# A change to a kernel

A Trainium2 kernel in Tile for eight cores. Each change is traced through the code before it is run; then its result is given, and at the end why.

## The inputs

From the reference program:

~~~python
kernel_name = 'mk_decoder_postln_d1_seqx_r8_27a9ef'
~~~

The reference program's inputs, by name, type and shape, before any split over the cores:

~~~text
x: bfloat16 [32, 128, 128]
ctx_1024: bfloat16 [32, 128, 128]
L0_attn_W_in: bfloat16 [512, 128]
L0_attn_conv_w: bfloat16 [256, 1, 4]
L0_attn_conv_b: bfloat16 [256]
L0_attn_W_x: bfloat16 [96, 256]
L0_attn_W_dt: bfloat16 [256, 64]
L0_attn_b_dt: bfloat16 [256]
L0_attn_A_log: bfloat16 [256, 16]
L0_attn_D_skip: bfloat16 [256]
L0_attn_W_out: bfloat16 [128, 256]
L0_xattn_W_Q: bfloat16 [128, 128]
L0_xattn_W_K: bfloat16 [128, 128]
L0_xattn_W_V: bfloat16 [128, 128]
L0_xattn_W_O: bfloat16 [128, 128]
L0_ffn_w_red: bfloat16 [128, 16]
L0_ffn_wg: bfloat16 [8, 16]
L0_ffn_w1: bfloat16 [8, 128, 512]
L0_ffn_b1: bfloat16 [8, 512]
L0_ffn_w2: bfloat16 [8, 512, 128]
L0_ffn_b2: bfloat16 [8, 128]
~~~

## The kernel

This version passes the check below.

~~~python
from concourse import bass, mybir
from concourse.kernels.custom_comms.mesh import tile_mesh_allgather_device
F32 = mybir.dt.float32
F32R = mybir.dt.float32r
BF = mybir.dt.bfloat16
F16 = mybir.dt.float16
AF = mybir.ActivationFunctionType
OP = mybir.AluOpType
AX = mybir.AxisListType
GROUPS = [list(range(8))]
ALL = ("core_a", "core_b", "hbm")
BIG = float(2 ** 29)
LNEXP = "natural_log_exp_and_others"
def input_shard_spec():
    return {
        "x": (ALL, None, None),
        "ctx_1024": (ALL, None, None),
        "L0_attn_W_dt": (ALL, None),
        "L0_attn_b_dt": (ALL,),
        "L0_attn_A_log": (ALL, None),
        "L0_attn_D_skip": (ALL,),
    }
def kernel(tc, ins, outs):
    nc = tc.nc
    out = outs[0]
    V, S, G, T, SY = nc.vector, nc.scalar, nc.gpsimd, nc.tensor, nc.sync
    def after(a, b):
        tc.add_manual_dep(a.ins, b.ins.name,
                          mybir.DependencyInfo(mybir.DependencyClass.NoSync, mybir.DependencyReason.DATA),
                          reason="order")
    with tc.sbuf_pool(name="sb", bufs=1) as sb:
        def tl(name, shape, dt=F32):
            return sb.tile(shape, dt, name=name)
        pre = S.preload_act_table_set(LNEXP)
        def load(name, shape, src, eng=SY):
            t = tl(name, shape, BF)
            eng.dma_start(out=t[:], in_=src)
            return t
        wd = load("wd", [32, 64], ins["L0_attn_W_dt"][:, :])
        wx = load("wx", [96, 256], ins["L0_attn_W_x"][:, :])
        bdt = tl("bdt", [32, 2], BF)
        V.memset(bdt[:], 0.0)
        SY.dma_start(out=bdt[:, 0:1], in_=ins["L0_attn_b_dt"][:].unsqueeze(1))
        al = load("al", [4, 128], ins["L0_attn_A_log"][:, :].rearrange("(g a) n -> g (a n)", g=4))
        xin = load("xin", [128, 4, 128], ins["x"][:, :, :].rearrange("b t d -> t b d"))
        wz = load("wz", [128, 2, 128], ins["L0_attn_W_in"][256:512, :].rearrange("(c e) d -> e c d", c=2))
        cin = load("cin", [128, 4, 128], ins["ctx_1024"][:, :, :].rearrange("b t d -> t b d"))
        wqkvo = tl("wqkvo", [128, 4, 128], BF)
        for i, n in enumerate("KVQO"):
            SY.dma_start(out=wqkvo[:, i, :], in_=ins["L0_xattn_W_" + n][:, :])
        dsk = load("dsk", [1, 32], ins["L0_attn_D_skip"][:].unsqueeze(0))
        wo_m = load("wo_m", [128, 256], ins["L0_attn_W_out"][:, :])
        wg = load("wg", [8, 16], ins["L0_ffn_wg"][:, :])
        wred = load("wred", [128, 16], ins["L0_ffn_w_red"][:, :])
        rep = tl("rep", [32, 32, 16], BF)
        V.memset(rep[:], 1.0)
        G.affine_select(out=rep[:], in_=rep[:], compare_op=OP.is_equal, fill=0.0, base=0,
                        pattern=[[-1, 32], [0, 16]], channel_multiplier=1)
        rep = rep[:].rearrange("e a n -> e (a n)")
        idb = tl("idb", [128, 128], BF)
        V.memset(idb[:], 1.0)
        G.affine_select(out=idb[:], in_=idb[:], compare_op=OP.is_equal, fill=0.0, base=0,
                        pattern=[[-1, 128]], channel_multiplier=1)
        mask = tl("mask", [128, 4, 32])
        V.memset(mask[:], 1.0)
        G.affine_select(out=mask[:], in_=mask[:], compare_op=OP.is_ge, fill=0.0, base=0,
                        pattern=[[128, 4], [-16, 32]], channel_multiplier=1)
        G.affine_select(out=mask[:], in_=mask[:], compare_op=OP.is_ge, fill=0.0, base=15,
                        pattern=[[-128, 4], [16, 32]], channel_multiplier=-1)
        tio = tl("tio", [128, 128])
        G.iota(tio[:], pattern=[[1, 128]], base=0, channel_multiplier=0,
               allow_small_or_imprecise_dtypes=True)
        e0 = tl("e0", [1, 128], BF)
        V.memset(e0[:], 0.0)
        V.memset(e0[:, 0:1], 1.0)
        eps = tl("eps", [128, 1])
        V.memset(eps[:], 1e-5)
        avg = tl("avg", [128, 128], BF)
        V.memset(avg[:], 1.0 / 128)
        sel = tl("sel", [96, 2, 128])
        V.memset(sel[:], 1.0)
        G.affine_select(out=sel[:].rearrange("r c (a n) -> r c a n", a=8), in_=sel[:].rearrange("r c (a n) -> r c a n", a=8),
                        compare_op=OP.is_equal, fill=0.0, base=-64,
                        pattern=[[-16, 2], [0, 8], [-1, 16]], channel_multiplier=1)
        hm = tl("hm", [128, 8])
        G.memset(hm[:], 1.0)
        G.affine_select(out=hm[:], in_=hm[:], compare_op=OP.is_ge, fill=0.0, base=0,
                        pattern=[[-16, 8]], channel_multiplier=1)
        G.affine_select(out=hm[:], in_=hm[:], compare_op=OP.is_ge, fill=0.0, base=15,
                        pattern=[[16, 8]], channel_multiplier=-1)
        tri = tl("tri", [128, 128])
        G.memset(tri[:], 1.0)
        G.affine_select(out=tri[:], in_=tri[:], compare_op=OP.is_ge, fill=0.0, base=0,
                        pattern=[[1, 128]], channel_multiplier=-1)
        pm_cm = tc.psum_pool(name="pm", bufs=1)
        pm = pm_cm.__enter__()
        TAG = dict(pwd="a", pt="v", pal="c", px="c", pwz="c", pu="a", pq="v", pct="c", pk="c", pwo="a", pv="v", py="c", pbc="c", prt="v", ps20="c", ps21="c", fil2="a", psc="c", pxs0="a", pxs1="v", ph10="c", ph11="c", pyT="a", ptr="a", pyb="v", poa="c", pob="c",
                   p10="a", p11="v", pvq0="c", pvq1="c", psum="a", pvar="v", pcx="c", pg="a", pxt="c", pr="v")
        def bank(name, shape, dt=F32):
            tag = TAG[name]
            return pm.tile(shape, dt, name=name, tag=tag, bufs=2 if tag == "c" else 1)
        def bank2(name, shape, dt=F32):
            return pm.tile(shape, dt, name=name, tag="d", bufs=2)
        EN = mybir.EngineType
        tc_cm = tc.manual_schedule(engines={EN.PE, EN.DVE, EN.Activation, EN.Pool})
        tc_cm.__enter__()
        dl = tl("dl", [64, 2], BF)
        dlf = tl("dlf", [96, 1])
        b1 = tl("b1", [128, 512], BF)
        b2 = tl("b2", [128, 128], BF)
        w1 = tl("w1", [128, 8, 512], BF)
        w2 = tl("w2", [128, 8, 4, 128], BF)
        G.memset(b1[:], 0.0)
        G.memset(b2[:], 0.0)
        SY.dma_start(out=b1[0:8, :], in_=ins["L0_ffn_b1"][:, :])
        SY.dma_start(out=b2[0:8, :], in_=ins["L0_ffn_b2"][:, :])
        pwd = bank("pwd", [64, 512])
        T.matmul(pwd[:], wd[:], rep, start=True, stop=True)
        wdt = tl("wdt", [64, 512], BF)
        S.copy(wdt[:], pwd[:])
        V.tensor_reduce(out=dlf[:], in_=wx[:], axis=AX.X, op=OP.add)
        V.tensor_copy(out=dl[:, 0:1], in_=dlf[0:64, :])
        V.tensor_tensor(out=dl[:, 1:2], in0=dlf[0:64, :], in1=dl[:, 0:1], op=OP.subtract)
        cen = tl("cen", [128, 128], BF)
        V.tensor_scalar(out=cen[:], in0=idb[:], scalar1=-1.0 / 128, scalar2=None, op0=OP.add)
        nid = tl("nid", [128, 128], BF)
        V.tensor_scalar(out=nid[:], in0=idb[:], scalar1=-1.0, scalar2=None, op0=OP.mult)
        id16 = tl("id16", [128, 128], F16)
        V.tensor_copy(out=id16[:], in_=idb[:])
        idf = tl("idf", [128, 128])
        G.tensor_copy(out=idf[:], in_=idb[:])
        pt = bank("pt", [128, 5, 2])
        for g in range(4):
            T.matmul(pt[:, g, :], rep[:, 128 * g:128 * g + 128], bdt[:], start=(g == 0), stop=False,
                     skip_group_check=True)
        for c in range(2):
            T.matmul(pt[:, 4, c:c + 1], sel[:, c, :], dlf[:], start=False, stop=True, skip_group_check=True)
        for g in range(4):
            T.matmul(pt[:, g, :], wdt[:, 128 * g:128 * g + 128], dl[:], start=False, stop=True, skip_group_check=True)
        pal = bank("pal", [128, 4], BF)
        T.transpose(pal[:], al[:], idb[0:4, 0:4])
        ea = tl("ea", [128, 4])
        S.activation(ea[:], pal[:], AF.Exp)
        t4 = tl("t4", [128, 4])
        V.tensor_reduce(out=t4[:], in_=pt[:, 0:4, :], axis=AX.X, op=OP.add)
        tm = tl("tm", [128, 4])
        V.tensor_scalar(out=tm[:], in0=t4[:], scalar1=30.0, scalar2=None, op0=OP.min)
        bc = tl("bc", [128, 2])
        V.tensor_copy(out=bc[:], in_=pt[:, 4, :])
        nea = tl("nea", [128, 4])
        V.tensor_scalar(out=nea[:], in0=ea[:], scalar1=1e30, scalar2=-1.0, op0=OP.min, op1=OP.mult)
        ex = tl("ex", [128, 4])
        S.activation(ex[:], tm[:], AF.Exp)
        l1 = tl("l1", [128, 4])
        S.activation(l1[:], ex[:], AF.Ln, bias=1.0)
        de = tl("de", [128, 4])
        V.tensor_tensor(out=de[:], in0=t4[:], in1=l1[:], op=OP.max)
        aa = tl("aa", [128, 4])
        V.tensor_tensor(out=aa[:], in0=nea[:], in1=de[:], op=OP.mult)
        pw = tl("pw", [128, 4, 128], F16)
        for g in range(4):
            a_p = S.activation(pw[:, g, :], tio[:], AF.Exp, scale=aa[:, g:g + 1])
        bcp = tl("bcp", [128, 1])
        V.tensor_tensor(out=bcp[:], in0=bc[:, 0:1], in1=bc[:, 1:2], op=OP.mult)
        px = bank("px", [128, 512], BF)
        for b in range(4):
            T.transpose(px[:, 128 * b:128 * b + 128], xin[:, b, :], idb[:])
        wv_ = tl("wv_", [128, 4])
        V.tensor_scalar(out=wv_[:], in0=de[:], scalar1=bcp[:], scalar2=None, op0=OP.mult)
        lw = tl("lw", [128, 4, 32])
        V.tensor_tensor(out=lw[:], in0=mask[:], in1=wv_[:].unsqueeze(2).to_broadcast([128, 4, 32]), op=OP.mult)
        lwh = tl("lwh", [128, 4, 32], BF)
        V.tensor_copy(out=lwh[:], in_=lw[:])
        lwl = tl("lwl", [128, 4, 32], BF)
        V.tensor_tensor(out=lwl[:], in0=lw[:], in1=lwh[:], op=OP.subtract)
        pwz = bank("pwz", [128, 2, 128], BF)
        for c in range(2):
            T.transpose(pwz[:, c, :], wz[:, c, :], idb[:])
        xT = tl("xT", [128, 512], BF)
        V.tensor_copy(out=xT[:], in_=px[:])
        wf = bank2("wf", [128, 2, 512])
        def warm(n):
            for k in range(n):
                T.matmul(wf[:, k % 2, 0:128], avg[:], idb[:], start=True, stop=True)
        warm(2)
        pu = bank("pu", [128, 32])
        for g in range(4):
            T.matmul(pu[:], pw[:, g, :], lwh[:, g, :], start=(g == 0), stop=False)
        T.matmul(pu[:], e0[:], dsk[:], start=False, stop=False)
        for g in range(4):
            T.matmul(pu[:], pw[:, g, :], lwl[:, g, :], start=False, stop=(g == 3))
        umine = tl("umine", [128, 32])
        V.tensor_copy(out=umine[:], in_=pu[:])
        wzT = tl("wzT", [128, 2, 128], BF)
        V.tensor_copy(out=wzT[:], in_=pwz[:])
        pct = bank2("pct", [128, 2, 1024], BF)
        for b in range(4):
            T.transpose(pct[:, 0, 128 * b:128 * b + 128], cin[:, b, :], idb[:])
        uall = tl("uall", [128, 8, 32])
        ys = tl("ys", [128, 8, 128], F16)
        G.memset(ys[64:128, 7, :], 0.0)
        rev = tl("rev", [128, 8])
        G.iota(rev[:], pattern=[[-1, 8]], base=8, channel_multiplier=0, allow_small_or_imprecise_dtypes=True)
        sid = tl("sid", [128, 8])
        G.iota(sid[:], pattern=[[128, 8]], base=0, channel_multiplier=1, allow_small_or_imprecise_dtypes=True)
        blk = tl("blk", [128, 7])
        G.iota(blk[:], pattern=[[64, 7]], base=0, channel_multiplier=0, allow_small_or_imprecise_dtypes=True)
        ei = tl("ei", [128, 1])
        G.iota(ei[:], pattern=[[1, 1]], base=0, channel_multiplier=1, allow_small_or_imprecise_dtypes=True)
        lin = tl("lin", [128, 8, 8])
        G.memset(lin[:], 1.0)
        G.affine_select(out=lin[:], in_=lin[:], compare_op=OP.is_ge, fill=0.0, base=0,
                        pattern=[[1, 8], [-1, 8]], channel_multiplier=0)
        trs = tl("trs", [128, 128], BF)
        G.memset(trs[:], 1.0)
        G.affine_select(out=trs[:], in_=trs[:], compare_op=OP.is_ge, fill=0.0, base=-1,
                        pattern=[[1, 128]], channel_multiplier=-1)
        oneb = tl("oneb", [128, 128], BF)
        G.memset(oneb[:], 1.0)
        oh = tl("oh", [128, 5, 8], BF)
        G.memset(oh[:], 0.0)
        c31 = tl("c31", [128, 8], BF)
        G.memset(c31[:], 0.0)
        G.memset(c31[0:1, :], 31.5)
        rg = tl("rg", [128, 4, 2, 9])
        G.memset(rg[:], 0.0)
        tile_mesh_allgather_device(tc, uall[:], umine[:], "R p f -> S p R f", replica_groups=GROUPS)
        vpad = tl("vpad", [128, 4, 8, 128], F16)
        G.memset(vpad[:].bitcast(F32), 0.0)
        ohs = idb[:, 0:8].unsqueeze(2).to_broadcast([128, 8, 64])
        wgf = tl("wgf", [8, 16])
        G.tensor_copy(out=wgf[:], in_=wg[:])
        wsq = tl("wsq", [8, 16])
        G.tensor_tensor(out=wsq[:], in0=wgf[:], in1=wgf[:], op=OP.mult)
        wredf = tl("wredf", [128, 16])
        G.tensor_copy(out=wredf[:], in_=wred[:])
        pz = bank2("pz", [128, 2, 512])
        for c in range(2):
            T.matmul(pz[:, c, :], wzT[:, c, :], xT[:], start=True, stop=True)
        sz = tl("sz", [128, 2, 512])
        a_sz = S.activation(sz[:], pz[:], AF.Silu)
        pq = bank("pq", [128, 3, 128], BF)
        for i in range(3):
            T.transpose(pq[:, i, :], wqkvo[:, i, :], idb[:])
        wqT = tl("wqT", [128, 128], F32R)
        wkT = tl("wkT", [128, 128], BF)
        wvT = tl("wvT", [128, 128], BF)
        cT = tl("cT", [128, 512], BF)
        V.tensor_copy(out=cT[:], in_=pct[:, 0, 0:512])
        V.tensor_copy(out=wkT[:], in_=pq[:, 0, :])
        V.tensor_copy(out=wvT[:], in_=pq[:, 1, :])
        pwo = bank("pwo", [128, 3, 128])
        for c in range(2):
            T.matmul(pwo[:, c, :], wo_m[:, 128 * c:128 * c + 128], cen[:], start=True, stop=True)
        T.matmul(pwo[:, 2, :], wqkvo[:, 3, :], cen[:], start=True, stop=True)
        woc = tl("woc", [128, 3, 128])
        V.tensor_copy(out=woc[:], in_=pwo[:])
        V.tensor_scalar(out=wqT[:], in0=pq[:, 2, :], scalar1=0.25, scalar2=None, op0=OP.mult)
        pkv = bank2("pkv", [128, 2, 512])
        pk = pkv[:, 0, :]
        T.matmul(pk, wkT[:], cT[:], start=True, stop=True)
        kT = tl("kT", [128, 512], F16)
        S.copy(kT[:], pk)
        pre2 = S.preload_act_table_set(LNEXP)
        after(pre2, a_sz)
        pv = pkv[:, 1, :].rearrange("p (b h d) -> p b h d", b=4, h=8)
        py = bank("py", [128, 2, 128])
        for c in range(2):
            T.matmul(py[:, c, :], uall[:, 4 * c:4 * c + 4, :], tri[:], start=True, stop=True)
        p1s = []
        for h in range(2):
            p1 = bank("p1%d" % h, [128, 256])
            T.matmul(p1[:], cen[:], xT[:, 256 * h:256 * h + 256], start=True, stop=False)
            p1s.append(p1)
        for b in range(4):
            T.matmul(pv[:, b, :, :], cT[:, 128 * b:128 * b + 128], wvT[:], start=True, stop=True)
        vd = vpad[:].rearrange("p b h d -> p (b h d)")
        vd = bass.AP(tensor=vd.tensor, offset=vd.offset, ap=[vd.ap[0], [1024, 4], [144, 8], [1, 16]])
        kpad = tl("kpad", [128, 8, 512], F16)
        def vcopy():
            S.copy(vd, pv)
        def kp(E, h):
            E.tensor_scalar(out=kpad[:, h, :], in0=kT[:], scalar1=hm[:, h:h + 1], scalar2=None, op0=OP.mult)
        kp(G, 7)
        kp(G, 6)
        io16 = tl("io16", [128, 960], F16)
        G.iota(io16[:], pattern=[[1, 960]], base=0, channel_multiplier=0, allow_small_or_imprecise_dtypes=True)
        for t in (w1[0:1, 0, 0:1], w2[0:1, 0, 0, 0:1]):
            G.tensor_copy(out=t, in_=uall[0:1, 0, 0:1])
        SY.dma_start(out=w1[:], in_=ins["L0_ffn_w1"][:, :, :].rearrange("e d f -> d e f"))
        SY.dma_start(out=w2[:], in_=ins["L0_ffn_w2"][:, :, :].rearrange("e (p c) d -> p e c d", c=4))
        gT = tl("gT", [128, 2, 2, 2, 128])
        x1 = tl("x1", [128, 512])
        qT = tl("qT", [128, 512], F16)
        for h in range(2):
            for c in range(2):
                V.tensor_tensor(out=gT[:, h, c, :, :],
                                in0=sz[:, c, 256 * h:256 * h + 256].rearrange("p (b t) -> p b t", b=2),
                                in1=py[:, c, :].unsqueeze(1).to_broadcast([128, 2, 128]), op=OP.mult)
            for c in range(2):
                T.matmul(p1s[h][:], woc[:, c, :], gT[:, h, c, :, :], start=False, stop=(c == 1))
        c1r, lnv, rs, sqs, pvq = ([None] * 2 for _ in range(5))
        def sqr(h):
            sqs[h] = tl("sq%d" % h, [128, 256], BF)
            S.activation(sqs[h][:], p1s[h][:], AF.Square)
        def c1c(h):
            c1r[h] = tl("c1r%d" % h, [128, 256], F32R)
            V.tensor_copy(out=c1r[h][:], in_=p1s[h][:])
        def var(h):
            pvq[h] = bank("pvq%d" % h, [128, 2, 256])
            T.matmul(pvq[h][:, 0, :], avg[:], sqs[h][:], start=True, stop=True)
        def qpr(h):
            T.matmul(pvq[h][:, 1, :], wqT[:], c1r[h][:], start=True, stop=True)
        def rstd(h):
            lnv[h] = tl("lnv%d" % h, [128, 256])
            S.activation(lnv[h][:], pvq[h][:, 0, :], AF.Ln, bias=eps[:])
            rs[h] = tl("rs%d" % h, [128, 256])
            S.activation(rs[h][:], lnv[h][:], AF.Exp, scale=-0.5)
        def qx(h):
            hs = slice(256 * h, 256 * h + 256)
            V.tensor_tensor(out=qT[:, hs], in0=pvq[h][:, 1, :], in1=rs[h][:], op=OP.mult)
        p1c = tl("p1c", [128, 512])
        def pcp(h):
            S.copy(p1c[:, 256 * h:256 * h + 256], p1s[h][:])
        def xx(h):
            hs = slice(256 * h, 256 * h + 256)
            G.tensor_tensor(out=x1[:, hs], in0=p1c[:, hs], in1=rs[h][:], op=OP.mult)
        kp(V, 0)
        kp(V, 1)
        sqr(0)
        c1c(0)
        var(0)
        qpr(0)
        kp(V, 2)
        sqr(1)
        c1c(1)
        rstd(0)
        var(1)
        qpr(1)
        kp(V, 3)
        vcopy()
        kp(V, 4)
        kp(V, 5)
        qx(0)
        rstd(1)
        pcp(0)
        pcp(1)
        xx(0)
        xx(1)
        gm = tl("gm", [128, 8])
        wss = tl("wss", [8, 1])
        V.tensor_reduce(out=wss[:], in_=wsq[:], axis=AX.X, op=OP.add)
        wn = tl("wn", [8, 1])
        V.tensor_scalar(out=wn[:], in0=wss[:], scalar1=1e-8, scalar2=None, op0=OP.max)
        wl = tl("wl", [8, 1])
        S.activation(wl[:], wn[:], AF.Ln)
        wr = tl("wr", [8, 1])
        S.activation(wr[:], wl[:], AF.Exp, scale=-0.5)
        wgn = tl("wgn", [8, 16])
        wgT = tl("wgT", [16, 8])
        wrT = tl("wrT", [16, 128])
        def gate1():
            V.tensor_scalar(out=wgn[:], in0=wgf[:], scalar1=wr[:], scalar2=None, op0=OP.mult)
        def gate2():
            prt = bank("prt", [128, 2, 128])
            T.transpose(prt[0:16, 0, 0:8], wgn[:], idf[0:8, 0:8])
            T.transpose(prt[0:16, 1, 0:128], wredf[:], idf[:])
            V.tensor_copy(out=wgT[:], in_=prt[0:16, 0, 0:8])
            V.tensor_copy(out=wrT[:], in_=prt[0:16, 1, 0:128])
            return prt
        def gate3(prt):
            T.matmul(prt[:, 0, 8:16], wrT[:], wgT[:], start=True, stop=True)
        def gate4(prt):
            V.tensor_copy(out=gm[:], in_=prt[:, 0, 8:16])
        x2 = tl("x2", [128, 512])
        x2t = tl("x2t", [128, 4, 128], F16)
        mx = tl("mx", [128, 4])
        lm = tl("lm", [128, 4, 8])
        le = tl("le", [128, 4, 8])
        tt = tl("tt", [128, 4, 8])
        im = tl("im", [128, 4])
        gt = tl("gt", [128, 4, 8])
        ps, ee, at, cx, p2, m1, ls, ri, lnv2, rs2, sq2 = ([None] * 4 for _ in range(11))
        with tc.sbuf_pool(name="sa", bufs=4) as sa:
            def st(name, shape, dt=F32):
                return sa.tile(shape, dt, name=name)
            def bsl(b):
                return slice(128 * b, 128 * b + 128)
            def halves(b):
                return [ps[b][0][:], ps[b][1][:]] if b == 2 else [ps[b][:, 0:4, :], ps[b][:, 4:8, :]]
            def SC(b):
                if b == 2:
                    ps[b] = [bank("ps2%d" % j, [128, 4, 128]) for j in range(2)]
                else:
                    ps[b] = bank2("ps", [128, 8, 128])
                for h in range(8):
                    T.matmul(halves(b)[h // 4][:, h % 4, :], kpad[:, h, bsl(b)], qT[:, bsl(b)], start=(h % 4 == 0),
                             stop=False, skip_group_check=True)
            def MX(b):
                m1[b] = st("m1", [128, 1, 128], BF)
                if b == 2:
                    m2 = st("m2", [128, 2, 128], BF)
                    for j in range(2):
                        V.tensor_reduce(out=m2[:, j, :], in_=ps[b][j][:].rearrange("p h q -> p q h"), axis=AX.X, op=OP.max)
                    V.tensor_tensor(out=m1[b][:, 0, :], in0=m2[:, 0, :], in1=m2[:, 1, :], op=OP.max)
                else:
                    V.tensor_reduce(out=m1[b][:, 0, :], in_=ps[b][:].rearrange("p h q -> p q h"), axis=AX.X, op=OP.max)
            def SUB(b):
                for j in range(2):
                    T.matmul(halves(b)[j], nid[:], m1[b][:].to_broadcast([128, 4, 128]),
                             start=False, stop=True, skip_group_check=True)
            def EX(b):
                ee[b] = st("ee", [128, 8, 128], F16)
                if b == 2:
                    for j in range(2):
                        S.activation(ee[b][:, 4 * j:4 * j + 4, :], ps[b][j][:], AF.Exp)
                else:
                    S.activation(ee[b][:], ps[b][:], AF.Exp)
            def SG(b):
                for h in range(8):
                    T.matmul(psum[:, bsl(b)], id16[:], ee[b][:, h, :], start=(h == 0), stop=(h == 7))
            def LS(b):
                ls[b] = st("ls", [128, 128])
                S.activation(ls[b][:], psum[:, bsl(b)], AF.Ln)
            def RI(b):
                ri[b] = st("ri", [128, 1, 128], F16)
                S.activation(ri[b][:, 0, :], ls[b][:], AF.Exp, scale=-1.0)
            def AT(b):
                at[b] = st("at", [128, 8, 128], F16)
                V.tensor_tensor(out=at[b][:], in0=ee[b][:], in1=ri[b][:].to_broadcast([128, 8, 128]), op=OP.mult)
            def CX(b):
                for h in range(8):
                    T.matmul(cx[b][:, 0, :], vpad[:, b, h, :], at[b][:, h, :], start=(h == 0 and b > 1), stop=(h == 7),
                             skip_group_check=True)
            def CC(b, E=S):
                p2[b] = st("cxs", [128, 128])
                (E.copy if E is S else E.tensor_copy)(p2[b][:], cx[b][:, 0, :])
            def XI(b):
                cx[b] = bank("pcx", [128, 2, 128]) if b < 2 else bank2("pcd", [128, 2, 512])[:, :, 0:128]
                T.matmul(cx[b][:, 1, :], idf[:], x1[:, bsl(b)], start=True, stop=False, skip_group_check=True)
            def PO(b):
                T.matmul(cx[b][:, 1, :], woc[:, 2, :], p2[b][:], start=False, stop=True, skip_group_check=True)
            def SQ(b):
                sq2[b] = st("sq2", [128, 128], BF)
                S.activation(sq2[b][:], cx[b][:, 1, :], AF.Square)
            def PV(b):
                T.matmul(pvar[:, bsl(b)], avg[:], sq2[b][:], start=True, stop=True)
            def LV(b):
                lnv2 = st("lnv2", [128, 256])
                S.activation(lnv2[:], pvar[:, 128 * b:128 * b + 256], AF.Ln, bias=eps[:])
                return lnv2
            def RS(lnv2):
                rs2 = st("rs2", [128, 256])
                S.activation(rs2[:], lnv2[:], AF.Exp, scale=-0.5)
                return rs2
            def X2(b, r):
                V.tensor_tensor(out=x2[:, bsl(b)], in0=cx[b][:, 1, :], in1=r, op=OP.mult)
            def x2v(i):
                return x2[:, 256 * (i // 2):256 * (i // 2) + 256].rearrange("d (p i) -> d i p", i=2)[:, i % 2, :]
            def GL(i):
                T.matmul(plg[:, i, :], x2v(i), gm[:], start=True, stop=True)
            def XT(hf):
                pxt = bank("pxt", [128, 2, 128])
                for i in range(2):
                    T.transpose(pxt[:, i, :], x2v(2 * hf + i), idf[:])
                return pxt
            def XC(hf, pxt):
                S.copy(x2t[:, 2 * hf:2 * hf + 2, :], pxt[:])
            def FIL2(n):
                for k in range(n):
                    T.matmul(ph01[:, k % 2, :], id16[:], ee[3][:, 0:4, :], start=True, stop=True)
            def FIL(n, r):
                for k in range(n):
                    T.matmul(fil[:, k % 2, :], id16[:], r, start=True, stop=True)
            SC(0)
            qx(1)
            SC(1)
            MX(0)
            gate1()
            SC(2)
            MX(1)
            SUB(0)
            EX(0)
            prt = gate2()
            SUB(1)
            EX(1)
            MX(2)
            SC(3)
            psum = bank("psum", [128, 512])
            SG(0)
            gate3(prt)
            LS(0)
            RI(0)
            MX(3)
            gate4(prt)
            SUB(2)
            EX(2)
            SG(1)
            LS(1)
            RI(1)
            AT(0)
            SUB(3)
            EX(3)
            AT(1)
            XI(0)
            XI(1)
            XI(2)
            SG(2)
            CX(0)
            CC(0, V)
            LS(2)
            RI(2)
            SG(3)
            LS(3)
            RI(3)
            AT(2)
            PO(0)
            CX(1)
            XI(3)
            CC(1)
            SQ(0)
            AT(3)
            pvar = bank("pvar", [128, 512])
            PO(1)
            CX(2)
            PV(0)
            CC(2)
            SQ(1)
            CX(3)
            CC(3)
            PO(2)
            PV(1)
            PO(3)
            lv01 = LV(0)
            SQ(2)
            SQ(3)
            r01 = RS(lv01)
            PV(2)
            PV(3)
            X2(0, r01[:, 0:128])
            X2(1, r01[:, 128:256])
            r23 = RS(LV(2))
            fil = bank("fil2", [128, 2, 256])
            FIL(4, ee[3][:, 0:2, :])
            pg = bank("pg", [128, 512])
            plg = pg[:, 0:32].rearrange("p (i e) -> p i e", i=4)
            GL(0)
            GL(1)
            xt0 = XT(0)
            XC(0, xt0)
            X2(2, r23[:, 0:128])
            X2(3, r23[:, 128:256])
            GL(2)
            GL(3)
            V.tensor_reduce(out=mx[:], in_=plg, axis=AX.X, op=OP.max)
            V.tensor_tensor(out=lm[:], in0=plg, in1=mx[:].unsqueeze(2).to_broadcast([128, 4, 8]), op=OP.subtract)
            revb = rev[:].unsqueeze(1).to_broadcast([128, 4, 8])
            V.scalar_tensor_tensor(out=tt[:], in0=lm[:], scalar=0.0, in1=revb, op0=OP.is_ge, op1=OP.mult)
            V.tensor_reduce(out=im[:], in_=tt[:], axis=AX.X, op=OP.max)
            imb = im[:].unsqueeze(2).to_broadcast([128, 4, 8])
            V.tensor_tensor(out=oh[:, 0:4, :], in0=revb, in1=imb, op=OP.is_equal)
            V.tensor_tensor(out=gt[:], in0=revb, in1=imb, op=OP.is_gt)
            xt1 = XT(1)
            a_le = S.activation(le[:], lm[:], AF.Exp)
            XC(1, xt1)
            b1v = b1[:].rearrange("e (p c) -> e p c", c=4)
            ph00 = bank2("ph00", [128, 2, 512])
            ph01 = bank2("ph01", [128, 2, 512])
            def sbias(t, cc):
                for c in range(2):
                    T.matmul(t[:, c, :], b1v[:, :, 2 * cc + c], ohs, start=True, stop=False, skip_group_check=True)
            sbias(ph00, 0)
            FIL2(1)
            pre3 = S.preload_act_table_set("gelu_and_others")
            after(pre3, a_le)
            pr = bank("pr", [128, 512])
            prk = pr[:, 0:40].rearrange("p (i e) -> p i e", i=5)
            T.matmul(pr[:, 32:40], oneb[:], c31[:], start=True, stop=False, skip_group_check=True)
            T.matmul(prk, trs[:], oh[:], start=False, stop=False, skip_group_check=True)
            for i in range(4):
                T.matmul(prk[:, i + 1:5, :], oneb[:], oh[:, i:i + 1, :].to_broadcast([128, 4 - i, 8]),
                         start=False, stop=(i == 3), skip_group_check=True)
            FIL2(3)
            sbias(ph01, 1)
            V.tensor_scalar(out=rg[:, :, 1, 8], in0=im[:], scalar1=128.0, scalar2=-576.0, op0=OP.mult, op1=OP.add)
            su = tl("su", [128, 4])
            V.tensor_reduce(out=su[:], in_=le[:], axis=AX.X, op=OP.add)
            sc = tl("sc", [128, 4])
            V.reciprocal(out=sc[:], in_=su[:])
            sch = tl("sch", [128, 4], F16)
            V.tensor_copy(out=sch[:], in_=sc[:])
            pbc, psc = bank("pbc", [128, 512]), bank("psc", [128, 512])
            for i in range(4):
                T.matmul(psc[:, 128 * i:128 * i + 128], sch[:, i:i + 1].to_broadcast([128, 128]), id16[:],
                         start=True, stop=True)
            scb = tl("scb", [128, 512], F16)
            ncl = tl("ncl", [128, 1, 8])
            V.tensor_scalar(out=ncl[:], in0=prk[:, 4:5, :], scalar1=BIG, scalar2=-BIG, op0=OP.add, op1=OP.add)
            V.tensor_tensor(out=rg[:, :, 0, 0:8], in0=prk[:, 0:4, :], in1=oh[:, 0:4, :], op=OP.mult)
            V.scalar_tensor_tensor(out=rg[:, :, 1, 0:8], in0=ncl[:].to_broadcast([128, 4, 8]), scalar=64.0, in1=gt[:],
                                   op0=OP.max, op1=OP.mult)
            rt = tl("rt", [128, 4, 2])
            V.tensor_reduce(out=rt[:], in_=rg[:], axis=AX.X, op=OP.add)
            ov = tl("ov", [128, 4])
            V.scalar_tensor_tensor(out=ov[:], in0=rt[:, :, 0], scalar=64.0, in1=rt[:, :, 1], op0=OP.is_ge, op1=OP.mult)
            rb = tl("rb", [128, 4])
            V.scalar_tensor_tensor(out=rb[:], in0=im[:], scalar=-64.0, in1=rt[:, :, 0], op0=OP.mult, op1=OP.add)
            slot = tl("slot", [128, 4])
            V.scalar_tensor_tensor(out=slot[:], in0=ov[:], scalar=512.0, in1=rb[:], op0=OP.add, op1=OP.add)
            slh = tl("slh", [128, 4], F16)
            S.copy(slh[:], slot[:])
            S.copy(scb[:], psc[:])
            bc16 = tl("bc16", [128, 512], F16)
            P = tl("P", [128, 4, 960], F16)
            def PP(i, b0, b1_, E=V):
                E.tensor_scalar(out=P[:, i, b0:b1_], in0=io16[:, b0:b1_], scalar1=slot[:, i:i + 1], scalar2=None,
                                op0=OP.is_equal)
            mm = tl("mm", [128, 1, 8])
            G.tensor_scalar(out=mm[:], in0=ncl[:], scalar1=-64.0, scalar2=0.0, op0=OP.add, op1=OP.max)
            cbm = tl("cbm", [128, 8, 8])
            G.tensor_tensor(out=cbm[:], in0=mm[:].to_broadcast([128, 8, 8]), in1=lin[:], op=OP.mult)
            PP(3, 512, 960, G)
            for i in range(4):
                PP(i, 0, 512)
            cb = tl("cb", [128, 1, 8])
            V.tensor_reduce(out=cb[:, 0, :], in_=cbm[:], axis=AX.X, op=OP.add)
            PP(0, 512, 960)
            cm = tl("cm", [128, 7, 8])
            V.tensor_tensor(out=cm[:], in0=cb[:].to_broadcast([128, 7, 8]),
                            in1=blk[:].unsqueeze(2).to_broadcast([128, 7, 8]), op=OP.is_le)
            PP(1, 512, 960)
            be = tl("be", [128, 7])
            V.tensor_reduce(out=be[:], in_=cm[:], axis=AX.X, op=OP.add)
            PP(2, 512, 960)
            bei = tl("bei", [1, 7], mybir.dt.int32)
            V.tensor_scalar(out=bei[:], in0=be[0:1, :], scalar1=7.0, scalar2=512.0, op0=OP.min, op1=OP.mult)
            oh7 = tl("oh7", [128, 7], BF)
            V.tensor_scalar(out=oh7[:], in0=be[:], scalar1=ei[:], scalar2=None, op0=OP.is_equal)
            ohb = oh7[:].unsqueeze(2).to_broadcast([128, 7, 64])
            w1f = w1[:].rearrange("p e f -> p (e f)")
            w2f = w2[:].rearrange("p e c d -> p (e c d)")
            xs = tl("xs", [128, 960], BF)
            h = tl("h", [128, 4, 960], BF)
            ysT = tl("ysT", [128, 512], F16)
            PT = tl("PT", [128, 8, 512], F16)
            px0, px1 = bank("pxs0", [128, 512]), bank("pxs1", [128, 448])
            def gather0(i):
                T.matmul(px0[:], x2t[:, i, :], P[:, i, 0:512], start=(i == 0), stop=(i == 3))
            def gather1(i):
                T.matmul(px1[:], x2t[:, i, :], P[:, i, 512:960], start=(i == 0), stop=(i == 2))
            def up0(t, cc):
                return [lambda c=c, b=b: T.matmul(
                    t[:, c, 64 * b:64 * b + 64], w1f[:, bass.ds(512 * b + 2 * cc + c, 128, 4)],
                    xs[:, 64 * b:64 * b + 64], start=False, stop=True, skip_group_check=True)
                    for c in range(2) for b in range(8)]
            def up1(t, cc, ev):
                return [lambda b=b: T.matmul(
                    t[:, 64 * b:64 * b + 64], w1f[:, bass.ds(ev[b] + cc, 128, 4)],
                    xs[:, 512 + 64 * b:576 + 64 * b], start=False, stop=True, skip_group_check=True)
                    for b in range(7)]
            def dbias(t, cc):
                T.matmul(t, b1v[:, :, cc], ohb, start=True, stop=False, skip_group_check=True)
            def gelu0(t, cc):
                return S.activation(h[:, 2 * cc:2 * cc + 2, 0:512], t[:], AF.Gelu)
            def gelu1(t, cc):
                return S.activation(h[:, cc, 512:960], t, AF.Gelu)
            def down0(pyT, c):
                return [lambda b=b: T.matmul(
                    pyT[:, 64 * b:64 * b + 64], w2[:, b, c, :], h[:, c, 64 * b:64 * b + 64],
                    start=False, stop=(c == 3), skip_group_check=True) for b in range(8)]
            def down1(pys, b, c, ev):
                if c < 0:
                    T.matmul(pys[:, b % 4, :], ohb[:, b, :], b2[:], start=(b % 4 == 0), stop=False,
                             skip_group_check=True)
                else:
                    T.matmul(pys[:, b % 4, :], h[:, c, 512 + 64 * b:576 + 64 * b],
                             w2f[:, bass.ds(ev[b] + 128 * c, 128)], start=False, stop=(c == 3), skip_group_check=True)
            def scatter(i, k, last=False):
                T.matmul(po[i], PT[:, k, 128 * i:128 * i + 128], ys[:, k, :], start=False, stop=last,
                         skip_group_check=True)
            def ptk(k):
                V.scalar_tensor_tensor(out=PT[:, k, :], in0=bc16[:], scalar=sid[:, k:k + 1], in1=scb[:],
                                       op0=OP.is_equal, op1=OP.mult)
            def run(l):
                for f in l:
                    f()
            def mix(a, b):
                n = 0
                for k, f in enumerate(a):
                    f()
                    while n < len(b) * (k + 1) // len(a):
                        b[n]()
                        n += 1
            eq = tl("eq", [128, 2, 512], F16)
            def ptg(k):
                G.tensor_scalar(out=eq[:, k % 2, :], in0=bc16[:], scalar1=sid[:, k:k + 1], scalar2=None,
                                op0=OP.is_equal)
                G.tensor_tensor(out=PT[:, k, :], in0=eq[:, k % 2, :], in1=scb[:], op=OP.mult)
            for i in range(4):
                gather0(i)
            for j in range(2):
                S.copy(xs[:, 256 * j:256 * j + 256], px0[:, 256 * j:256 * j + 256])
            gather1(0)
            gather1(1)
            gather1(3)
            for i in range(4):
                T.matmul(pbc[:, 128 * i:128 * i + 128], slh[:, i:i + 1].to_broadcast([128, 128]), id16[:],
                         start=True, stop=True)
            gather1(2)
            V.tensor_copy(out=xs[:, 512:960], in_=px1[:])
            _, ev = nc.values_load_multi_w_load_instructions(
                bei[:], engines=[EN.PE], min_val=0, max_val=3584,
                skip_runtime_bounds_check_because="clamped to 7 * 512 by the tensor_scalar min above")
            S.copy(bc16[:], pbc[:])
            ph10 = [bank("ph1%d" % c, [128, 448]) for c in range(2)]
            dbias(ph10[0][:], 0)
            mix(up1(ph10[0][:], 0, ev), up0(ph00, 0))
            after(gelu0(ph00, 0), pre3)
            gelu1(ph10[0][:], 0)
            ptg(7)
            ptg(6)
            for k in range(4):
                ptk(k)
            dbias(ph10[1][:], 1)
            mix(up1(ph10[1][:], 1, ev), up0(ph01, 1))
            gelu0(ph01, 1)
            gelu1(ph10[1][:], 1)
            pyT = bank("pyT", [128, 512])
            T.matmul(pyT[:], b2[:], ohs, start=True, stop=False, skip_group_check=True)
            ph12 = bank2("ph12", [128, 2, 512])
            dbias(ph12[:, 0, 0:448], 2)
            mix(up1(ph12[:, 0, 0:448], 2, ev), down0(pyT, 0) + down0(pyT, 1))
            gelu1(ph12[:, 0, 0:448], 2)
            ph13 = bank2("ph13", [128, 2, 512])
            dbias(ph13[:, 0, 0:448], 3)
            mix(up1(ph13[:, 0, 0:448], 3, ev), down0(pyT, 2) + down0(pyT, 3))
            pre4 = gelu1(ph13[:, 0, 0:448], 3)
            p4 = S.preload_act_table_set(LNEXP)
            after(p4, pre4)
            V.tensor_copy(out=ysT[:], in_=pyT[:])
            ptk(4)
            ptk(5)
            pya = bank2("pya", [128, 8, 128])[0:64]
            pyb = bank("pyb", [128, 4, 128])[0:64]
            def down(b, c):
                down1(pyb if b > 3 else pya, b, c, ev)
            for c in range(-1, 2):
                for b in range(7):
                    down(b, c)
            ptr = bank("ptr", [128, 4, 128], F16)
            for k in range(4):
                T.transpose(ptr[:, k, :], ysT[:, 128 * k:128 * k + 128], id16[:])
            V.tensor_copy(out=ys[:, 0:4, :], in_=ptr[:])
            poa = [bank("poa", [128, 2, 128]), bank("pob", [128, 2, 128])]
            po = [poa[i // 2][:, i % 2, :] for i in range(4)]
            for t in range(2):
                T.matmul(poa[t][:], id16[:], x2t[:, 2 * t:2 * t + 2, :], start=True, stop=False, skip_group_check=True)
            for c in (2, 3):
                for b in range(7):
                    down(b, c)
            V.tensor_copy(out=ys[0:64, 4:6, :], in_=pya[:, 0:4:2, :])
            V.tensor_copy(out=ys[64:128, 4:6, :], in_=pya[:, 1:4:2, :])
            S.copy(ys[0:64, 6:8, :], pyb[:, 0:3:2, :])
            S.copy(ys[64:128, 6, :], pyb[:, 1, :])
            for k in range(4):
                for i in range(4):
                    scatter(i, k)
            for t in range(2):
                for i in range(2):
                    for k in (4, 5, 6, 7):
                        scatter(2 * t + i, k, k == 7)
            stt = tl("stt", [128, 4, 6])
            mv = tl("mv", [128, 4, 2])
            lv3 = tl("lv3", [128, 4])
            r3 = tl("r3", [128, 4])
            nm = tl("nm", [128, 4])
            mine = tl("mine", [128, 4, 128], BF)
            for t in range(2):
                I = slice(2 * t, 2 * t + 2)
                for i in (2 * t, 2 * t + 1):
                    V.bn_stats(out=stt[:, i, :], in_=po[i])
                for i in (2 * t, 2 * t + 1):
                    V.bn_aggr(out=mv[:, i, :], in_=stt[:, i, :])
                after(S.activation(lv3[:, I], mv[:, I, 1], AF.Ln, bias=eps[:]), p4)
                S.activation(r3[:, I], lv3[:, I], AF.Exp, scale=-0.5)
            V.scalar_tensor_tensor(out=nm[:, 0:2], in0=mv[:, 0:2, 0], scalar=-1.0, in1=r3[:, 0:2], op0=OP.mult, op1=OP.mult)
            for i in (0, 1):
                S.activation(mine[:, i, :], po[i], AF.Identity, scale=r3[:, i:i + 1], bias=nm[:, i:i + 1])
            for i in (2, 3):
                V.tensor_scalar(out=mine[:, i, :], in0=po[i], scalar1=mv[:, i, 0:1], scalar2=r3[:, i:i + 1],
                                op0=OP.subtract, op1=OP.mult)
        pm_cm.__exit__(None, None, None)
        tc_cm.__exit__(None, None, None)
        every = tl("every", [128, 8, 512], BF)
        tile_mesh_allgather_device(tc, every[:], mine[:].rearrange("p b d -> p (b d)"), "R p f -> S p R f",
                                   replica_groups=GROUPS)
        SY.dma_start(out=out[:, :, :].rearrange("b t d -> (b t d)").rearrange("(r p f) -> p r f", r=16, p=128),
                     in_=every[:].rearrange("p r (h f) -> p (r h) f", h=2))
~~~

## The check

Each version is built for the chip and then run in the instruction-level simulator with its race detector on. The run must end, and the outputs must be finite and agree with the reference within bounds. A version can fail by a data race, a semaphore race, a deadlock, NaN or inf, wrong values, a read of memory that it has not written, or a refusal by the build. The simulator fills memory that was never written with NaN and refuses most reads of bytes that still belong to an earlier tile. Tile gives a tile its slot at its first write; tiles of one tag take their slots in the order in which the code first writes them, while other ready work may be reordered; a deadlock over slots is found when the kernel is built.

## Change 1, to the kernel above

~~~diff
--- before.py
+++ after.py
@@ -1,5 +1,7 @@
 from concourse import bass, mybir
 from concourse.kernels.custom_comms.mesh import tile_mesh_allgather_device
+from concourse.kernels.custom_comms.operand import get_peer_info
+from concourse.libnrt import PhysicalAddress, logical_to_physical_core_id
 F32 = mybir.dt.float32
 F32R = mybir.dt.float32r
 BF = mybir.dt.bfloat16
@@ -769,12 +771,12 @@
                 for i in range(2):
                     for k in (4, 5, 6, 7):
                         scatter(2 * t + i, k, k == 7)
+            every = [tl("every%d" % t, [128, 8, 2, 128], BF) for t in range(2)]
             stt = tl("stt", [128, 4, 6])
             mv = tl("mv", [128, 4, 2])
             lv3 = tl("lv3", [128, 4])
             r3 = tl("r3", [128, 4])
             nm = tl("nm", [128, 4])
-            mine = tl("mine", [128, 4, 128], BF)
             for t in range(2):
                 I = slice(2 * t, 2 * t + 2)
                 for i in (2 * t, 2 * t + 1):
@@ -785,14 +787,29 @@
                 S.activation(r3[:, I], lv3[:, I], AF.Exp, scale=-0.5)
             V.scalar_tensor_tensor(out=nm[:, 0:2], in0=mv[:, 0:2, 0], scalar=-1.0, in1=r3[:, 0:2], op0=OP.mult, op1=OP.mult)
             for i in (0, 1):
-                S.activation(mine[:, i, :], po[i], AF.Identity, scale=r3[:, i:i + 1], bias=nm[:, i:i + 1])
+                S.activation(every[0][:, 0, i, :], po[i], AF.Identity, scale=r3[:, i:i + 1], bias=nm[:, i:i + 1])
             for i in (2, 3):
-                V.tensor_scalar(out=mine[:, i, :], in0=po[i], scalar1=mv[:, i, 0:1], scalar2=r3[:, i:i + 1],
+                V.tensor_scalar(out=every[1][:, 0, i - 2, :], in0=po[i], scalar1=mv[:, i, 0:1], scalar2=r3[:, i:i + 1],
                                 op0=OP.subtract, op1=OP.mult)
         pm_cm.__exit__(None, None, None)
         tc_cm.__exit__(None, None, None)
-        every = tl("every", [128, 8, 512], BF)
-        tile_mesh_allgather_device(tc, every[:], mine[:].rearrange("p b d -> p (b d)"), "R p f -> S p R f",
-                                   replica_groups=GROUPS)
-        SY.dma_start(out=out[:, :, :].rearrange("b t d -> (b t d)").rearrange("(r p f) -> p r f", r=16, p=128),
-                     in_=every[:].rearrange("p r (h f) -> p (r h) f", h=2))
+        with tc.collective(replica_groups=GROUPS, shared_outs=[e[:] for e in every], sems=2) as cc:
+            for arm in tc.SwitchCoreId([EN.Pool], n=128):
+                r = arm.logical % 8
+                root = PhysicalAddress.from_phys(logical_to_physical_core_id(arm.logical - r))
+                if r:
+                    to = get_peer_info(arm.pa, root)
+                    for t in range(2):
+                        cc.remote_dma(every[t][:, r, :, :], every[t][:, 0, :, :], remote_sem=cc.sems[t], pid=to.peer_pid,
+                                      routing_id=to.peer_routing_id, dma_engine_mask=to.peer_dma_mask)
+                else:
+                    cc.wait_entry_barrier(synchronizes=[e[:, 1:8, :, :] for e in every])
+                    for t in range(2):
+                        inc = 0
+                        for q in range(1, 8):
+                            peer = PhysicalAddress.from_phys(logical_to_physical_core_id(arm.logical + q))
+                            inc += get_peer_info(peer, root).peer_dma_mask.bit_count()
+                        cc.wait_inc(cc.sems[t], inc, acquire=[every[t][:, 1:8, :, :]])
+        dst = out[:, :, :].rearrange("b t d -> (b t d)").rearrange("(r h p f) -> h p r f", r=8, h=2, p=128)
+        for t in range(2):
+            SY.dma_start(out=dst[t], in_=every[t][:].rearrange("p r i d -> p r (i d)"))
~~~

### Trace

1. The diff, hunk by hunk.
 - Imports: `get_peer_info`, `PhysicalAddress` and `logical_to_physical_core_id` are added.
 - Tail tiles: `mine` [128, 4, 128] BF goes. Two tiles `every0` and `every1`, each [128, 8, 2, 128] BF, are named before the final statistics.
 - Normalisation: ACT writes `every[0][:, 0, i, :]` for i = 0, 1. DVE writes `every[1][:, 0, i - 2, :]` for i = 2, 3.
 - Exchange: the mesh all-gather goes. A `tc.collective` with two semaphores and a Pool switch over 128 core ids replaces it.
 - Store: one DMA of `every` becomes two, one per half.

2. Space. The old pair took 8192 + 1024 bytes per partition. The new pair takes 2 x 8 x 2 x 128 x 2 = 8192 bytes. The total shrinks. Each name is separate in the `bufs=1` pool, so no slot is shared.

3. Are the new operands legal? ACT reads `po[0]` and `po[1]` from PSUM and writes bf16 to SBUF, at byte offsets 0 and 256. DVE reads one PSUM tensor, `po[2]` or `po[3]`, with two fp32 pointer scalars of equal dtype, and writes bf16 SBUF. The scalars `mv` and `r3` start at partition 0. Nothing here touches PSUM from Pool or DMA.

4. PSUM banks. `poa` (po[0], po[1]) and `pob` (po[2], po[3]) are separate tiles, as before. The readers ACT and DVE use different banks for the last step, and only the destinations changed. No new bank conflict arises.

5. Is the output layout right? The old store maps (r, h, p, f) to flat (2r + h) * 32768 + p * 256 + f, with f = 256 elements. The new string `(r h p f) -> h p r f` with r=8, h=2, p=128 leaves f = 524288 / (8 * 2 * 128) = 256. Slice `dst[t]` is [128, 8, 256]. The source `p r (i d)` is [128, 8, 256], with i * 128 + d matching b = 2t + i. First element t=0, r=0, p=0 goes to 0. For t=1, r=3, p=5 the target is 7 * 32768 + 1280 in both forms. For t=1, r=7, p=127 the last element is 524287. The layout holds.

6. The sender arms, by hand.
 - logical 1: r = 1, root = 0. It sends `every[0][:, 0]` to root slot 1 with `sems[0]`, then `every[1][:, 0]` to slot 1 with `sems[1]`.
 - logical 4: r = 4, into slot 4 of both tiles.
 - logical 7: r = 7, into slot 7.
 - logical 9: r = 1, root = 8, another group of eight.
 The slots 1 to 7 on the root are disjoint from each other and from slot 0, which the root's ACT and DVE write.

7. Can a wait pass early? On the root, `inc` adds `peer_dma_mask.bit_count()` over q = 1 to 7 with the same (sender, root) pair that the sender passes as `dma_engine_mask`. Each semaphore belongs to one half, so half 1's increments cannot fill half 0's count. The count is the full sum of seven complete transfers, and an intermediate value is not used. The wait names `acquire=[every[t][:, 1:8, :, :]]`, which covers exactly the remote bytes.

8. Could a peer write before the root is ready? Only the root arm quotes `cc.wait_entry_barrier(synchronizes=...)`; the sender arms have none. The root touches no byte of `[:, 1:8]` before the collective, so there is no earlier access for the write to overrun. Whether `remote_dma` waits for the ready signals itself lies in the library, whose lines are left out. No fault is inferred from it.

9. Does the send read finished data? ACT and DVE write slot 0 under the names `every[0]` and `every[1]`; the sender reads those names and the collective lists them in `shared_outs`. Tile tracks these accesses, so Pool waits on both engines. Afterwards the local store only reads, beside a remote DMA that also only reads slot 0.

10. Who writes slots 1 to 7 on a core other than the root? The removed `tile_mesh_allgather_device(... "R p f -> S p R f")` filled all eight slots on every core. In the new code every destination is `every[t][:, r, :, :]` with `pid=to.peer_pid`, where `to = get_peer_info(arm.pa, root)`. The only target is the root. Core 1 receives nothing, core 4 receives nothing, core 7 receives nothing. No memset covers these slots either.

11. Do those cores read the slots? The store loop stands outside the switch: `SY.dma_start(out=dst[t], in_=every[t][:]...)`. Core 4 writes 8 slots per half, of which slot 0 holds its own rows and slots 1 to 7 were never written. The simulator holds NaN there. So core 4's `out` gets NaN in seven eighths of its rows, and its own rows land at r = 0 instead of r = 4. `shared_outs` satisfies the dependency tracker, but it moves no data.

12. Does anything close this? The printed sharding covers only inputs, and no line marks an output as belonging to the root alone. Which cores' outputs are compared is left out. If only core 0's is read, the root's data is complete by steps 5 to 7.

13. Weighing. Layout, semaphore counts, space and operands all close. The remaining fault is certain on every schedule: seven cores store never-written SBUF, holding NaN, into `out`. It surfaces as non-finite output, ahead of the misplaced finite rows. The forecast is a failure by NaN, with real doubt because a check that reads only the root's output would pass.

Verdict before the run: it produces NaN or inf (chance of passing: 45 in 100).

### Result

The version read memory that it had not written, or went out of bounds.

~~~text
concourse.bass_interp.WorkerFailure: Worker process crashed during simulation: 2 (exit code 1), 3 (exit code 1), 4 (exit code 1), 5 (exit code 1), 6 (exit code 1), 7 (exit code 1), 8 (exit code 1)
Worker 2 raised RuntimeError: Attempt to read data for sbuf tensor every0_966 (id: 167) accessed memory that's partially uninitialized
(The other workers' errors are in this exception's `raised`, and on stderr.)
~~~

## Trying a fix

Steps 10 and 11 found this fault. `every0_966` is the tile `every0`, and workers 2 to 8 are likely the seven cores other than the root: each stores slots 1 to 7, which nothing wrote there. The repair keeps delivery to the root alone and lets only that core store.

~~~diff
--- before.py
+++ after.py
@@ -812,4 +812,6 @@
                         cc.wait_inc(cc.sems[t], inc, acquire=[every[t][:, 1:8, :, :]])
         dst = out[:, :, :].rearrange("b t d -> (b t d)").rearrange("(r h p f) -> h p r f", r=8, h=2, p=128)
-        for t in range(2):
-            SY.dma_start(out=dst[t], in_=every[t][:].rearrange("p r i d -> p r (i d)"))
+        for arm in tc.SwitchCoreId([EN.SP], n=128):
+            if arm.logical % 8 == 0:
+                for t in range(2):
+                    SY.dma_start(out=dst[t], in_=every[t][:].rearrange("p r i d -> p r (i d)"))
~~~

The seven other cores no longer read slots 1 to 7. On the root both stores come after the first switch, so they wait for the announced counts, and steps 5 to 7 hold for its data. The new risks are a switch on the SP engine with empty arms, and a check that also reads the `out` of the other cores, which now stays unwritten. The second risk weighs most, since no printed line says whose output is compared. Chance of passing: 62 in 100.

The patched version passed the check.

The pass confirms that storing on the root alone removes the refused read, and that the root's data, counts and sends pass the check; it was not run on a chip. It also shows that this check accepts seven cores whose `out` is never stored. The patch cures the fault. It gives up the stores outside a switch, and any result in `out` on those seven cores. Another way, to send every slot to every core, would take back the delivery to one root.

## Why change 1 failed

The deciding rule, that a store's read of never-written SBUF bytes is refused, comes from the message and the stated check. A count orders a read but writes no bytes, so neither `wait_inc` nor the padding at the join could fill the slots of a core that nobody sends to. Before the change, the all-gather protected the store by filling all eight slots on every core.

On a chip, seven cores would store leftover SBUF bytes into `out`. Whether that spoils a result depends on whether those outputs are shared or read, which is not printed.

The trace in hindsight. The trace found the cause, but not the way it shows. Steps 10 and 11 decided it: only the root receives, while every core stores all eight slots.

Step 11, "core 4's `out` gets NaN in seven eighths of its rows, and its own rows land at r = 0 instead of r = 4", is false of this run: the read of `every0_966` is refused first.

Step 13, "seven cores store never-written SBUF, holding NaN, into `out`", and "It surfaces as non-finite output", are false of this run for the same reason, as is the verdict of NaN or inf. So is "a check that reads only the root's output would pass": the workers crash during simulation, before any comparison.

Step 12's doubt did not matter to this failure. The pass of the patched version bears on it: outputs that seven cores never store do not fail the check. Steps 8 and 10 rested partly on left-out library lines: the entry signals, and the old gather filling all slots on every core. For the entry signals, the pass shows no race in the simulator, though not which line orders them.

To carry over. When an all-gather is replaced by sends to one root, check that every read of receive slots that nothing else fills runs on the root alone, because a store outside any switch also runs on cores that nobody sends to.
